# A change to a kernel

A Trainium2 kernel in raw Bass. Each change is traced through the code before it is run; then its result is given, and at the end why.

## The inputs

From the reference program:

~~~python
kernel_name = 'mk_seq_preln_d1_jaxref_r8_30cbd6'
_drawn_inputs = setup_inputs
def setup_inputs(seed: int=0):
    np.random.seed(seed)
    _w = jnp.asarray
    def _L0_attn_setup():
        import jax, jax.numpy as jnp
        import numpy as np
        DIM = 128
        B, N = (8, 512)
        EPS = 1e-06
        key = jax.random.key(seed)
        k1, k2, k3, k4 = jax.random.split(key, 4)
        x = jax.random.normal(k1, (B, N, DIM), dtype=jnp.float32)
        s = 1.0 / np.sqrt(DIM)
        W_qkv = jax.random.uniform(k2, (3 * DIM, DIM), jnp.float32, -s, s)
        W_out = jax.random.uniform(k3, (DIM, DIM), jnp.float32, -s, s)
        b_out = jax.random.uniform(k4, (DIM,), jnp.float32, -s, s)
        return {'x': x, 'W_qkv': W_qkv, 'W_out': W_out, 'b_out': b_out}
    _L0_attn_in = _L0_attn_setup()
    def _L0_ffn_setup():
        import math
        import jax, jax.numpy as jnp
        from jax import lax
        import numpy as np
        E = 16
        K = 2
        CF = 1.25
        key = jax.random.key(seed)
        k0, k1, k2, k3, k4 = jax.random.split(key, 5)
        B, S, D, H = (2, 256, 128, 128)
        scale = 0.02
        return {'x': jax.random.normal(k0, (B, S, D), dtype=jnp.float32), 'router_w': jax.random.normal(k1, (D, E), dtype=jnp.float32) * scale, 'gate_w': jax.random.normal(k2, (E, D, H), dtype=jnp.float32) * scale, 'up_w': jax.random.normal(k3, (E, D, H), dtype=jnp.float32) * scale, 'down_w': jax.random.normal(k4, (E, H, D), dtype=jnp.float32) * scale}
    _L0_ffn_in = _L0_ffn_setup()
    _d = {'L0_attn_x': _L0_attn_in['x'], 'L0_attn_W_qkv': _L0_attn_in['W_qkv'], 'L0_attn_W_out': _L0_attn_in['W_out'], 'L0_attn_b_out': _L0_attn_in['b_out'], 'L0_ffn_router_w': _L0_ffn_in['router_w'], 'L0_ffn_gate_w': _L0_ffn_in['gate_w'], 'L0_ffn_up_w': _L0_ffn_in['up_w'], 'L0_ffn_down_w': _L0_ffn_in['down_w']}
    _x0 = _d['L0_attn_x']
    _d['L0_attn_x'] = jax.random.normal(jax.random.fold_in(jax.random.key(seed), 1), (16, 256, 128), dtype=_x0.dtype)
    del _x0
    return _d
def setup_inputs(seed=0):
    import zlib
    import numpy as np
    out = dict(_drawn_inputs(seed))
    spreads = {}
    factors = {'L0_ffn_router_w': 8.0, 'L0_ffn_gate_w': 8.0, 'L0_ffn_up_w': 8.0, 'L0_ffn_down_w': 8.0}
    for name, (base, spread) in spreads.items():
        noise = np.random.default_rng([zlib.crc32(name.encode()), seed]).standard_normal(out[name].shape)
        drawn = base * np.exp(spread * noise) if base else spread * noise
        out[name] = jnp.asarray(drawn.astype(out[name].dtype))
    for name, factor in factors.items():
        out[name] = (out[name] * factor).astype(out[name].dtype)
    return out
~~~

## The kernel

This version passes the check below. Parts that the changes do not touch are left out, as marked.

~~~python
import concourse.bass as bass
from concourse import mybir
from concourse.alu_op_type import AluOpType as ALU
from contextlib import ExitStack
def linear_attention_moe(nc, x, w_qkv, w_out, b_out, router_w, gate_w, up_w, down_w,
                         xbuf, y2, out):
    F32, BF16 = mybir.dt.float32, mybir.dt.bfloat16
    I32, U32 = mybir.dt.int32, mybir.dt.uint32
    ACT = mybir.ActivationFunctionType
    AX = mybir.AxisListType.X
    P = 128
    NB, N, D = x.shape
    TB = N // P
    NT = NB * TB
    E = router_w.shape[1]
    K = 2
    CAP = -(-NB * N * K * 5 // (E * 4))
    BLK = 256
    A = BLK // P
    MAXB = -(-K * CAP // BLK)
    PITCH = MAXB * BLK + BLK
    SPARE = E * PITCH
    U = 4
    MINTURNS = 3
    SPARES = MINTURNS * U - CAP * K // BLK
    DROPPED = SPARE + SPARES * BLK
    MAXN = K * NB * N // BLK + E
    MAXN += -MAXN % U
    NTOK = NB * N
    W = D + 4
    FIRST, TOKEN = D, D + 1
    R = 4
    FIRSTS = (0, 1, 4, 8, 12, 16)
    MAGIC = float(0x5f3759df)
    ATT_EPS, LN_EPS = 1e-6, 1e-5
    with ExitStack() as ctx:
        def sb(name, shape, dt=F32):
            return ctx.enter_context(nc.sbuf_tensor(name, shape, dt))
        def sem(name):
            return ctx.enter_context(nc.semaphore(name))
        banks = [ctx.enter_context(nc.psum_tensor(f"bank{i}", [P, 512], F32)) for i in range(8)]
# ... lines 42 to 56 left out
        before = sb("before", [P, P], BF16)
# ... lines 58 to 76 left out
        wts = sb("wts", [P, NT, K])
        st1 = sb("st1", [P, NT, 6])
        st2 = sb("st2", [P, R, TB, 6])
        mv1 = sb("mv1", [P, NT, 2])
        rs1 = sb("rs1", [P, NT])
        nb1 = sb("nb1", [P, NT])
        nw1 = sb("nw1", [P, 3, NT])
        nw1_i = sb("nw1_i", [P, NT], I32)
        mv2 = sb("mv2", [P, R, TB, 2])
        rs2 = sb("rs2", [P, R * TB])
        nb2 = sb("nb2", [P, R * TB])
        nw2 = sb("nw2", [P, 3, R * TB])
        nw2_i = sb("nw2_i", [P, R * TB], I32)
        xn = sb("xn", [P, R, TB, D])
        xnT = sb("xnT", [P, R, N])
        qk = sb("qk", [P, R, 2 * N])
        gs = sb("gs", [P, R, 2 * D + 1])
        den = sb("den", [P, R, TB])
        zz = sb("zz", [P, R, TB])
        xf = sb("xf", [P, R, TB, W])
        xfT = sb("xfT", [P, R, N])
        lmax = sb("lmax", [P, R, TB])
        lsub = sb("lsub", [P, R, TB, E])
        ex = sb("ex", [P, R, TB, E])
# ... lines 101 to 134 left out
        second = sb("second", [P, U, A])
        dst = sb("dst", [P, U, A], U32)
        G = 4
# ... lines 138 to 143 left out
        d_spare = sem("d_spare")
        c_tail = sem("c_tail")
        c_pool = sem("c_pool")
        c_dve = sem("c_dve")
        c_w = sem("c_w")
        c_wc = sem("c_wc")
        names = ("st1 ag1 nb1 newton nb2 xn T cT QK qr qk G gT M ms O den zz xb x1 st2 ag2 xf T2 cT2 R lmax lsub ex "
                 "mx ix esum rec wraw oh s1 s2 rank rsel p1 pos psel red kept slotk slots tags").split()
        S = {n: sem("a_" + n) for n in names}
        d_sc = [sem(f"d_sc{i}") for i in range(R)]
        t_names = "cnt_ps cnt cnt2 tail more nblk cum skip done blocks eblk skipped skips tables"
        T = {n: sem("t_" + n) for n in t_names.split()}
        d_tail = sem("d_tail")
# ... lines 157 to 159 left out
        B = {n: sem("b_" + n) for n in b_names}
# ... lines 161 to 163 left out
        d_out = sem("d_out")
        def need(eng, s, n):
            if not (isinstance(n, int) and n <= 0):
                eng.wait_ge(s, n)
# ... lines 168 to 171 left out
        XQ = NT // 4
        def run(steps, order):
            for s in steps:
                for stage, lag in order:
                    if 0 <= s - lag < NB:
                        stage(s - lag)
        STEPS = range(-3, NB + 5)
        def write_tails(eng, half):
            eng.wait_ge(T["tail"], 1)
            for e in range(half, E, 2):
                r = eng.value_load(tail_i[0:1, e:e + 1], min_val=e * PITCH, max_val=e * PITCH + K * CAP)
                eng.dma_start(xbuf[bass.ds(r, BLK), :].rearrange("(p a) w -> p a w", a=A),
                              tailrows[:, :, :]).then_inc(d_tail, 16)
        @block.sync
        def _(sp):
            sp.dma_start(xs[:, 0:XQ, :], x_t[:, 0:XQ, :]).then_inc(d_x[0], 16)
            sp.dma_start(wqkv_sb[:, :, :], w_qkv.rearrange("(c p) d -> p c d", p=P)).then_inc(d_w, 16)
            sp.dma_start(wout_sb[:, :], w_out).then_inc(d_w, 16)
            sp.dma_start(rw_sb[:, :], router_w).then_inc(d_w, 16)
            sp.dma_start(brow[0:1, :], b_out.rearrange("(a d) -> a d", a=1)).then_inc(d_w, 16)
            for i in range(1, 4):
                sp.dma_start(xs[:, i * XQ:(i + 1) * XQ, :], x_t[:, i * XQ:(i + 1) * XQ, :]).then_inc(d_x[i], 16)
            sp.dma_start(gu_sb[:, 0:E, 0:D], gate_w.rearrange("e d h -> d e h")).then_inc(d_gu, 16)
            sp.dma_start(gu_sb[:, 0:E, D:2 * D], up_w.rearrange("e d h -> d e h")).then_inc(d_gu, 16)
            sp.dma_start(dn_sb[:, 0:E, :], down_w.rearrange("e h d -> h e d")).then_inc(d_dn, 16)
            sp.wait_ge(c_pool, 2)
            sp.wait_ge(c_tail, 2)
            for i in range(SPARES):
                sp.dma_start(xbuf[SPARE + i * BLK:SPARE + (i + 1) * BLK, :].rearrange("(p a) w -> p a w", a=A),
                             tailrows[:, :, :]).then_inc(d_spare, 16)
            sp.dma_start(y2.rearrange("(p r) d -> p r d", p=P),
                         zeros[:, :].unsqueeze(1).to_broadcast([P, K * NTOK // P, D])).then_inc(d_zero, 16)
            write_tails(sp, 0)
            sp.wait_ge(T["tables"], 1)
            turns = sp.value_load(turns_i[0:1, 0:1], min_val=0, max_val=MAXN // U - MINTURNS) + MINTURNS
            sp.wait_ge(d_spare, 16 * SPARES)
            sp.wait_ge(d_tail, 16 * E)
            for i in range(4):
                sp.wait_ge(d_sc[i], 4 * NT * K)
            def load(b, u, again):
                if again:
                    sp.wait_ge(B["xeT_ps"], b - U + 1)
                    sp.wait_ge(B["dst"], b - U + 1)
                    r = sp.value_load(row_i[0:1, bass.ds(b, 1)], min_val=0, max_val=DROPPED - BLK)
                else:
                    r = sp.value_load(row_i[0:1, b:b + 1], min_val=0, max_val=DROPPED - BLK)
                sp.dma_start(xe[:, u, :, :].rearrange("p a w -> p (a w)"),
                             xbuf[bass.ds(r, BLK), :].rearrange("(p a) w -> p (a w)", a=A)).then_inc(d_xe[u], 16)
            for u in range(U):
                load(u, u, False)
            with sp.Fori(1, turns) as i:
                for u in range(U):
                    load(U * i + u, u, True)
            sp.wait_ge(y_all, 1)
            for g in range(NT // G):
                sp.dma_start(yg[:, 0, G * g:G * g + G, :], y2_t[:, G * g:G * g + G, :]).then_inc(d_yg[g], 16)
            for g in range(NT // G):
                sp.wait_ge(f_out, G * (g + 1))
                sp.dma_start(out_t[:, G * g:G * g + G, :], xa[:, G * g:G * g + G, :]).then_inc(d_out, 16)
            sp.wait_ge(d_out, 16 * (NT // G))
        @block.gpsimd
        def _(pool):
            nc.gpsimd.memset(zeros[:, :], 0.0).then_inc(c_pool, 1)
            nc.gpsimd.memset(tailrows[:, :, :], 0.0).then_inc(c_pool, 1)
            nc.gpsimd.memset(ident[:, :], 0.0).then_inc(c_pool, 1)
            nc.gpsimd.memset(tri_f[:, :], 1.0).then_inc(c_pool, 1)
            nc.gpsimd.iota(iota_i[:, 0, :], pattern=[[1, E]], base=0, channel_multiplier=0).then_inc(c_pool, 1)
            nc.gpsimd.iota(iota_i[:, 1, :], pattern=[[PITCH, E]], base=0, channel_multiplier=0).then_inc(c_pool, 1)
            nc.gpsimd.iota(tok_i[:, :], pattern=[[P, NT]], base=0, channel_multiplier=1).then_inc(c_pool, 1)
            nc.gpsimd.iota(blk_i[:, :], pattern=[[1, MAXN]], base=0, channel_multiplier=0).then_inc(c_pool, 1)
            nc.gpsimd.iota(steps_i[:, :], pattern=[[BLK, MAXB]], base=0, channel_multiplier=0).then_inc(c_pool, 1)
            pool.wait_ge(c_pool, 9)
            nc.gpsimd.memset(tailrows[:, :, FIRST:FIRST + 1], -1.0).then_inc(c_tail, 1)
            nc.gpsimd.memset(tailrows[:, :, TOKEN:TOKEN + 1], float(K * NTOK)).then_inc(c_tail, 1)
            nc.gpsimd.affine_select(out=ident[:, :], in_=ident[:, :], compare_op=ALU.not_equal, fill=1.0,
                                    base=0, pattern=[[-1, P]], channel_multiplier=1).then_inc(c_pool, 1)
            nc.gpsimd.affine_select(out=tri_f[:, :], in_=tri_f[:, :], compare_op=ALU.is_gt, fill=0.0,
                                    base=0, pattern=[[1, P]], channel_multiplier=-1).then_inc(c_pool, 1)
            def scatter_rows(c):
                def stage(g):
                    if c == 0:
                        pool.wait_ge(S["slots"], g + 1)
                        pool.wait_ge(S["tags"], g + 1)
                    j = c // K
                    col = (TB * g + j) * K + c % K
                    nc.gpsimd.indirect_dma_start(
                        out=xbuf, out_offset=bass.IndirectOffsetOnAxis(ap=slots[:, col:col + 1], axis=0),
                        in_=xf[:, g % R, j, :], in_offset=None,
                        bounds_check=SPARE - 1, oob_is_err=False).then_inc(d_sc[g % R], 16)
                return stage
            run(STEPS, [(scatter_rows(c), 3) for c in range(TB * K)])
            pool.wait_ge(T["tables"], 1)
            turns = pool.value_load(turns_i[0:1, 0:1], min_val=0, max_val=MAXN // U - MINTURNS) + MINTURNS
            pool.wait_ge(d_zero, 16)
            def scatter(b, u):
                pool.wait_ge(B["dst"], b + 1)
                pool.sem_inc(B["seen_ye"], 1)
                pool.wait_ge(B["ye"], b + 1)
                pool.sem_inc(B["seen_ye"], 1)
                for a in range(A):
                    nc.gpsimd.indirect_dma_start(
                        out=y2, out_offset=bass.IndirectOffsetOnAxis(ap=dst[:, u, a:a + 1], axis=0),
                        in_=ye[:, u, a, :], in_offset=None,
                        bounds_check=K * NTOK - 1, oob_is_err=False).then_inc(d_ye[u], 16)
            with pool.Fori(0, turns) as i:
                for u in range(U):
                    scatter(U * i + u, u)
            for u in range(U):
                pool.wait_ge(d_ye[u], 16 * A * turns)
                pool.sem_inc(B["seen_ye"], 1)
            pool.sem_inc(y_all, 1)
        @block.scalar
        def _(act):
# ... lines 285 to 291 left out
            def cast(name, src, g, out, psum):
                act.wait_ge(S[src], g + 1)
                nc.scalar.activation(out, psum, ACT.Copy).then_inc(S[name], 1)
            def xn_of(q):
                act.wait_ge(S["nb1"], next(c for c in range(1, len(FIRSTS)) if q < FIRSTS[c]))
                for j in range(TB):
                    t = TB * q + j
                    ins = nc.scalar.activation(xn[:, q % R, j, :], xs[:, t, :], ACT.Identity,
                                               bias=nb1[:, t:t + 1], scale=rs1[:, t:t + 1])
                ins.then_inc(S["xn"], 1)
            def xnT_copy(q):
                cast("cT", "T", q, xnT[:, q % R, :], banks[0][:, 0:N])
            def relu(q):
                act.wait_ge(S["QK"], q + 1)
                nc.scalar.activation(qk[:, q % R, :], banks[1][:, :], ACT.Relu).then_inc(S["qr"], 1)
            def relu_eps(q):
                act.wait_ge(S["qr"], q + 1)
                nc.scalar.activation(qk[:, q % R, :], qk[:, q % R, :], ACT.Identity, bias=eps_col[:, :]).then_inc(S["qk"], 1)
            def g_copy(q):
                cast("gT", "G", q, gs[:, q % R, 0:D + 1], banks[2][:, 0:D + 1])
            def m_copy(q):
                cast("ms", "M", q, gs[:, q % R, D + 1:], banks[3][:, 0:D])
            def xf_of(g):
                act.wait_ge(S["nb2"], g + 1)
                if g >= R:
                    act.wait_ge(d_sc[g % R], 16 * TB * K * (g // R))
                for j in range(TB):
                    r = g % R * TB + j
                    ins = nc.scalar.activation(xf[:, g % R, j, 0:D], xa[:, TB * g + j, :], ACT.Identity,
                                               bias=nb2[:, r:r + 1], scale=rs2[:, r:r + 1])
                ins.then_inc(S["xf"], 1)
            def xfT_copy(g):
                cast("cT2", "T2", g, xfT[:, g % R, :], banks[5][:, 0:N])
            def exponent(g):
                act.wait_ge(S["lsub"], g + 1)
                nc.scalar.activation(ex[:, g % R, :, :], lsub[:, g % R, :, :], ACT.Exp).then_inc(S["ex"], 1)
            def tags(g):
                act.wait_ge(S["ix"], g + 1)
                nc.scalar.activation(xf[:, g % R, :, FIRST], tix[:, g % R, :, 0], ACT.Copy)
                nc.scalar.activation(xf[:, g % R, :, TOKEN], tok_f[:, TB * g:TB * g + TB], ACT.Copy).then_inc(S["tags"], 1)
            act.wait_ge(c_dve, 16)
            run(STEPS, [(xfT_copy, 3), (g_copy, 1), (relu, 0), (m_copy, 1), (exponent, 3), (relu_eps, 0), (xnT_copy, -1),
                        (tags, 3), (xf_of, 2), (xn_of, -3)])
            write_tails(act, 1)
            act.wait_ge(T["tables"], 1)
            turns = act.value_load(turns_i[0:1, 0:1], min_val=0, max_val=MAXN // U - MINTURNS) + MINTURNS
            def xeT_copy(b, u):
                act.wait_ge(B["xeT_ps"], b + 1)
                nc.scalar.activation(xeT[:, u % 2, :], banks[u % 2][:, 0:A * P], ACT.Copy).then_inc(B["xeT"], 1)
            def silu(b, u):
                act.wait_ge(B["gu_ps"], b + 1)
                nc.scalar.activation(sg[:, u % 2, :], banks[2 + u % 2][:, 0:A * P], ACT.Silu).then_inc(B["sg"], 1)
            def y_copy(b, u, turn):
                act.wait_ge(B["y_ps"], b + 1)
                if turn is not None:
                    act.wait_ge(d_ye[u], 16 * A * turn)
                nc.scalar.activation(ye[:, u, :, :], banks[4 + u % 2][:, 0:A * D].rearrange("p (a d) -> p a d", a=A),
                                     ACT.Copy).then_inc(B["ye"], 1)
# ... lines 350 to 357 left out
            y_copy(1, 1, None)
            def turn(i, first):
                for u in range(U):
                    xeT_copy(U * i + u, u)
                    silu(U * i + u - 1, (u - 1) % U)
                    y_copy(U * i + u - 2, (u - 2) % U, i if u >= 2 else None if first else i - 1)
# ... lines 364 to 368 left out
            y_copy(U * turns - 1, U - 1, turns - 1)
            act.wait_ge(y_all, 1)
            for g in range(NT // G):
                act.dma_start(yg[:, 1, G * g:G * g + G, :], y2_t[:, NT + G * g:NT + G * g + G, :]).then_inc(d_yg[g], 16)
        @block.vector
        def _(dve):
            dve.wait_ge(c_pool, 11)
            nc.vector.tensor_copy(before[:, :], tri_f[:, :]).then_inc(c_dve, 1)
            nc.vector.memset(ones_bf[:, :], 1.0).then_inc(c_dve, 1)
            nc.vector.memset(ones_row[:, :], 1.0).then_inc(c_dve, 1)
            nc.vector.memset(ones_col[:, :], 1.0).then_inc(c_dve, 1)
            nc.vector.memset(eps_col[:, :], ATT_EPS).then_inc(c_dve, 1)
            nc.vector.tensor_copy(iota_e[:, :], iota_i[:, 0, :]).then_inc(c_dve, 1)
            nc.vector.tensor_copy(base_e[:, :], iota_i[:, 1, :]).then_inc(c_dve, 1)
            nc.vector.tensor_copy(tok_f[:, :], tok_i[:, :]).then_inc(c_dve, 1)
            nc.vector.tensor_copy(blk_f[:, :], blk_i[:, :]).then_inc(c_dve, 1)
            nc.vector.tensor_scalar(blkrow_f[:, :], blk_i[:, :], float(BLK), None, ALU.mult).then_inc(c_dve, 1)
            nc.vector.memset(xf[:, :, :, W - 2:W], 0.0).then_inc(c_dve, 1)
            nc.vector.tensor_copy(steps_f[:, :], steps_i[:, :]).then_inc(c_dve, 1)
            nc.vector.memset(seen[:, 0, 0, :, :], 0.0).then_inc(c_dve, 1)
            nc.vector.memset(gu_sb[:, E, :], 0.0).then_inc(c_dve, 1)
            nc.vector.memset(dn_sb[:, E, :], 0.0).then_inc(c_dve, 1)
            nc.vector.memset(onesE[:, :], 1.0).then_inc(c_dve, 1)
            dve.wait_ge(c_dve, 16)
            dve.wait_ge(c_wc, 1)
            newtons = 0
            def newton(mv, nw, nw_i, rs, c):
                ve, a, b, y = nw[:, 0, c], nw[:, 1, c], nw[:, 2, c], rs[:, c]
                ops = [lambda: nc.vector.tensor_scalar(ve, mv, LN_EPS, None, ALU.add),
                       lambda: nc.vector.tensor_scalar(nw_i[:, c], ve.bitcast(I32), 1, None, ALU.logical_shift_right),
                       lambda: nc.vector.tensor_scalar(y.bitcast(I32), nw_i[:, c], -1.0, MAGIC, ALU.mult, ALU.add)]
                for _ in range(3):
                    ops += [lambda: nc.vector.tensor_tensor(a, y, y, ALU.mult),
                            lambda: nc.vector.scalar_tensor_tensor(out=b, in0=a, scalar=-0.5, in1=ve, op0=ALU.mult, op1=ALU.mult),
                            lambda: nc.vector.scalar_tensor_tensor(out=y, in0=b, scalar=1.5, in1=y, op0=ALU.add, op1=ALU.mult)]
                return ops
            after = {}
            def newton_step(chain, op):
                nonlocal newtons
                need(dve, S["newton"], after.get(chain, 0))
                op().then_inc(S["newton"], 1)
                newtons += 1
                after[chain] = newtons
            def first_layernorm(c):
                t0, t1 = TB * FIRSTS[c], TB * FIRSTS[c + 1]
                for i in range(4):
                    if t0 <= i * XQ < t1 or i == t0 // XQ:
                        dve.wait_ge(d_x[i], 16)
                for t in range(t0, t1):
                    ins = nc.vector.bn_stats(st1[:, t, :], xs[:, t, :])
                ins.then_inc(S["st1"], 1)
                dve.wait_ge(S["st1"], c + 1)
                for t in range(t0, t1):
                    ins = nc.vector.bn_aggr(mv1[:, t, :], st1[:, t, :])
                ins.then_inc(S["ag1"], 1)
                dve.wait_ge(S["ag1"], c + 1)
                for op in newton(mv1[:, t0:t1, 1], nw1, nw1_i, rs1, slice(t0, t1)):
                    newton_step(("first", c), op)
                dve.wait_ge(S["newton"], newtons)
                nc.vector.scalar_tensor_tensor(out=nb1[:, t0:t1], in0=mv1[:, t0:t1, 0], scalar=-1.0, in1=rs1[:, t0:t1],
                                               op0=ALU.mult, op1=ALU.mult).then_inc(S["nb1"], 1)
            def second_deviation(k):
                def stage(g):
                    if k == 0:
                        dve.wait_ge(S["ag2"], g + 1)
                    r = g % R
                    newton_step(("second", g), newton(mv2[:, r, :, 1], nw2, nw2_i, rs2, slice(r * TB, r * TB + TB))[k])
                return stage
            def nb_of(g):
                r = g % R
                dve.wait_ge(S["newton"], after["second", g])
                nc.vector.scalar_tensor_tensor(out=nb2[:, r * TB:r * TB + TB], in0=mv2[:, r, :, 0], scalar=-1.0,
                                               in1=rs2[:, r * TB:r * TB + TB], op0=ALU.mult, op1=ALU.mult).then_inc(S["nb2"], 1)
            def add_bias(c):
                dve.wait_ge(d_x[c], 16)
                nc.vector.tensor_tensor(xa[:, c * XQ:(c + 1) * XQ, :], xs[:, c * XQ:(c + 1) * XQ, :],
                                        bias_bc[:, :].unsqueeze(1).to_broadcast([P, XQ, D]), ALU.add).then_inc(S["xb"], 1)
            def attention_sums(q):
                return banks[4][:, 0:TB * (D + 1)].rearrange("p (t d) -> p t d", t=TB)
            def den_of(q):
                dve.wait_ge(S["O"], q + 1)
                nc.vector.tensor_scalar(den[:, q % R, :], attention_sums(q)[:, :, 0], ATT_EPS, None, ALU.add).then_inc(S["den"], 1)
            def zz_of(q):
                dve.wait_ge(S["den"], q + 1)
                nc.vector.reciprocal(zz[:, q % R, :], den[:, q % R, :]).then_inc(S["zz"], 1)
            def x1_of(q):
                dve.wait_ge(S["zz"], q + 1)
                if q % (NB // 4) == 0:
                    dve.wait_ge(S["xb"], q // (NB // 4) + 1)
                for j in range(TB):
                    t = TB * q + j
                    ins = nc.vector.scalar_tensor_tensor(out=xa[:, t, :], in0=attention_sums(q)[:, j, 1:], scalar=zz[:, q % R, j:j + 1],
                                                         in1=xa[:, t, :], op0=ALU.mult, op1=ALU.add)
                ins.then_inc(S["x1"], 1)
            def st2_of(q):
                dve.wait_ge(S["x1"], q + 1)
                for j in range(TB):
                    ins = nc.vector.bn_stats(st2[:, q % R, j, :], xa[:, TB * q + j, :])
                ins.then_inc(S["st2"], 1)
            def ag2_of(q):
                dve.wait_ge(S["st2"], q + 1)
                for j in range(TB):
                    ins = nc.vector.bn_aggr(mv2[:, q % R, j, :], st2[:, q % R, j, :])
                ins.then_inc(S["ag2"], 1)
            def logits():
                return banks[6][:, 0:TB * E].rearrange("p (t e) -> p t e", t=TB)
            def lmax_of(g):
                dve.wait_ge(S["R"], g + 1)
                nc.vector.reduce_max(lmax[:, g % R, :], logits(), AX).then_inc(S["lmax"], 1)
            def lsub_of(g):
                dve.wait_ge(S["lmax"], g + 1)
                nc.vector.tensor_tensor(lsub[:, g % R, :, :], logits(), lmax[:, g % R, :].unsqueeze(2).to_broadcast([P, TB, E]),
                                        ALU.subtract).then_inc(S["lsub"], 1)
            def top_of(g):
                dve.wait_ge(S["ex"], g + 1)
                for j in range(TB):
                    ins = nc.vector.max(top[:, g % R, j, :], ex[:, g % R, j, :])
                ins.then_inc(S["mx"], 1)
            def index_of(g):
                dve.wait_ge(S["mx"], g + 1)
                for j in range(TB):
                    ins = nc.vector.max_index(tix[:, g % R, j, :], top[:, g % R, j, :], ex[:, g % R, j, :])
                ins.then_inc(S["ix"], 1)
            def esum_of(g):
                nc.vector.reduce_sum(esum[:, g % R, :], ex[:, g % R, :, :], AX).then_inc(S["esum"], 1)
            def rsum_of(g):
                dve.wait_ge(S["esum"], g + 1)
                nc.vector.reciprocal(rsum[:, g % R, :], esum[:, g % R, :]).then_inc(S["rec"], 1)
            def wraw_of(g):
                dve.wait_ge(S["rec"], g + 1)
                nc.vector.tensor_tensor(wraw[:, g % R, :, :], top[:, g % R, :, 0:K],
                                        rsum[:, g % R, :].unsqueeze(2).to_broadcast([P, TB, K]), ALU.mult).then_inc(S["wraw"], 1)
            def onehot_of(g):
                dve.wait_ge(S["ix"], g + 1)
                nc.vector.tensor_tensor(oh[:, TB * g:TB * g + TB, :, :],
                                        iota_e[:, :].unsqueeze(1).unsqueeze(1).to_broadcast([P, TB, K, E]),
                                        tix[:, g % R, :, 0:K].unsqueeze(3).to_broadcast([P, TB, K, E]),
                                        ALU.is_equal).then_inc(S["oh"], 1)
            def seen_first(g):
                dve.wait_ge(S["oh"], g + 1)
                need(dve, S["s2"], g)
                nc.vector.tensor_tensor(seen[:, g % R, 1, :, :], seen[:, g % R, 0, :, :], oh[:, TB * g, :, :],
                                        ALU.add).then_inc(S["s1"], 1)
            def seen_second(g):
                dve.wait_ge(S["s1"], g + 1)
                nc.vector.tensor_tensor(seen[:, (g + 1) % R, 0, :, :], seen[:, g % R, 1, :, :], oh[:, TB * g + 1, :, :],
                                        ALU.add).then_inc(S["s2"], 1)
            def place(g):
                dve.wait_ge(S["rank"], g + 1)
                rk = banks[7][:, 0:TB * K * E].rearrange("p (t k e) -> p t k e", t=TB, k=K)
                nc.vector.tensor_tensor(sel[:, g % R, 0, :, :, :], rk, oh[:, TB * g:TB * g + TB, :, :], ALU.mult).then_inc(S["rsel"], 1)
                nc.vector.scalar_tensor_tensor(out=p1[:, g % R, :, :], in0=rk[:, :, 1, :], scalar=float(CAP),
                                               in1=base_e[:, :].unsqueeze(1).to_broadcast([P, TB, E]),
                                               op0=ALU.min, op1=ALU.add).then_inc(S["p1"], 1)
                dve.wait_ge(S["p1"], g + 1)
                nc.vector.scalar_tensor_tensor(out=pos[:, g % R, :, :], in0=rk[:, :, 0, :], scalar=float(CAP),
                                               in1=p1[:, g % R, :, :], op0=ALU.min, op1=ALU.add).then_inc(S["pos"], 1)
            def psel_of(g):
                dve.wait_ge(S["pos"], g + 1)
                nc.vector.tensor_tensor(sel[:, g % R, 1, :, :, :], pos[:, g % R, :, :].unsqueeze(2).to_broadcast([P, TB, K, E]),
                                        oh[:, TB * g:TB * g + TB, :, :], ALU.mult).then_inc(S["psel"], 1)
            def red_of(g):
                dve.wait_ge(S["rsel"], g + 1)
                dve.wait_ge(S["psel"], g + 1)
                nc.vector.reduce_sum(rank_slot[:, g % R, :, :, :], sel[:, g % R, :, :, :, :], AX).then_inc(S["red"], 1)
            def kept_of(g):
                dve.wait_ge(S["red"], g + 1)
                nc.vector.tensor_scalar(kept[:, TB * g:TB * g + TB, :], rank_slot[:, g % R, 0, :, :], float(CAP), None,
                                        ALU.is_lt).then_inc(S["kept"], 1)
            def slotk_of(g):
                dve.wait_ge(S["kept"], g + 1)
                nc.vector.scalar_tensor_tensor(out=slotk[:, g % R, :, :], in0=rank_slot[:, g % R, 1, :, :], scalar=float(-DROPPED),
                                               in1=kept[:, TB * g:TB * g + TB, :], op0=ALU.add, op1=ALU.mult).then_inc(S["slotk"], 1)
            def slots_of(g):
                dve.wait_ge(S["slotk"], g + 1)
                nc.vector.tensor_scalar(slots[:, TB * K * g:TB * K * (g + 1)],
                                        slotk[:, g % R, :, :].rearrange("p t k -> p (t k)"), float(DROPPED), None,
                                        ALU.add).then_inc(S["slots"], 1)
            def wts_of(g):
                dve.wait_ge(S["wraw"], g + 1)
                nc.vector.tensor_tensor(wts[:, TB * g:TB * g + TB, :], wraw[:, g % R, :, :], kept[:, TB * g:TB * g + TB, :], ALU.mult)
            first_layernorm(0)
            first_layernorm(1)
            n = [second_deviation(k) for k in range(12)]
            order = [(n[3], 2), (seen_second, 4), (n[4], 2), (lmax_of, 3), (n[5], 2), (lsub_of, 3), (n[6], 2), (esum_of, 4),
                     (n[7], 2), (rsum_of, 4), (n[8], 2), (wraw_of, 4), (top_of, 3), (n[9], 2), (wts_of, 4), (index_of, 3),
                     (n[10], 2), (onehot_of, 3), (n[11], 2), (seen_first, 3), (nb_of, 2), (den_of, 1), (zz_of, 1),
                     (x1_of, 1), (place, 3), (st2_of, 1), (psel_of, 3), (ag2_of, 1), (red_of, 3), (kept_of, 3),
                     (slotk_of, 3), (n[0], 1), (slots_of, 3), (n[1], 1), (n[2], 1)]
            early = {-2: (0, None), -1: (1, 2), 0: (None, 3), 1: (2, None), 2: (3, 4)}
            for s in STEPS:
                bias, firsts = early.get(s, (None, None))
                if bias is not None:
                    add_bias(bias)
                if firsts is not None:
                    first_layernorm(firsts)
                run([s], order)
            dve.wait_ge(T["cnt_ps"], 1)
            nc.vector.tensor_scalar(cnt[:, :], banks[7][:, 0:E], float(CAP), None, ALU.min).then_inc(T["cnt"], 1)
            dve.wait_ge(T["cnt"], 1)
            nc.vector.scalar_tensor_tensor(out=cnt2[:, :], in0=banks[7][:, E:2 * E], scalar=float(CAP), in1=cnt[:, :],
                                           op0=ALU.min, op1=ALU.add).then_inc(T["cnt2"], 1)
            dve.wait_ge(T["cnt2"], 1)
            nc.vector.tensor_tensor(tail_i[:, :], cnt2[:, :], base_e[:, :], ALU.add).then_inc(T["tail"], 1)
            nc.vector.tensor_tensor(more[:, :, :], cnt2[:, :].unsqueeze(2).to_broadcast([P, E, MAXB]),
                                    steps_f[:, :].unsqueeze(1).to_broadcast([P, E, MAXB]), ALU.is_gt).then_inc(T["more"], 1)
            dve.wait_ge(T["more"], 1)
            nc.vector.reduce_sum(nblk[:, :], more[:, :, :], AX).then_inc(T["nblk"], 1)
            dve.wait_ge(T["nblk"], 1)
            nc.vector.tensor_tensor_scan(cum[:, :], onesE[:, :], nblk[:, :], 0.0, ALU.mult, ALU.add).then_inc(T["cum"], 1)
            dve.wait_ge(T["cum"], 1)
            nc.vector.tensor_tensor(done[:, :, :], cum[:, :].unsqueeze(1).to_broadcast([P, MAXN, E]),
                                    blk_f[:, :].unsqueeze(2).to_broadcast([P, MAXN, E]), ALU.is_le).then_inc(T["done"], 1)
            nc.vector.tensor_scalar(skip[:, :], nblk[:, :], float(-BLK), float(PITCH), ALU.mult, ALU.add).then_inc(T["skip"], 1)
            nc.vector.tensor_scalar(blocks[:, :], cum[:, E - 1:E], float(MINTURNS * U), None, ALU.max).then_inc(T["blocks"], 1)
            dve.wait_ge(T["done"], 1)
            nc.vector.reduce_sum(eblk[:, :], done[:, :, :], AX).then_inc(T["eblk"], 1)
# ... lines 586 to 588 left out
            nc.vector.tensor_tensor(skipped[:, :, :], done[:, :, :], skip[:, :].unsqueeze(1).to_broadcast([P, MAXN, E]),
                                    ALU.mult).then_inc(T["skipped"], 1)
            dve.wait_ge(T["skipped"], 1)
            nc.vector.reduce_sum(skips[:, :], skipped[:, :, :], AX).then_inc(T["skips"], 1)
# ... lines 593 to 598 left out
            def weights(b, u, again):
                e = dve.value_load(exp_i[0:1, bass.ds(b, 1)] if again else exp_i[0:1, b:b + 1], min_val=0, max_val=E)
                if again or u >= 2:
                    dve.wait_ge(B["gu_ps"], b - 1)
                    if again:
                        dve.sem_inc(B["seen_gu"], 1)
                nc.vector.tensor_copy(guw[:, u % 2, :], gu_sb[:, bass.ds(e, 1), :].rearrange("p o h -> p (o h)")).then_inc(B["guw"], 1)
# ... lines 606 to 617 left out
            def hidden(b, u):
                dve.wait_ge(B["sg"], b + 1)
                nc.vector.tensor_tensor(hT[:, u % 2, :], sg[:, u % 2, :], banks[2 + u % 2][:, A * P:2 * A * P],
                                        ALU.mult).then_inc(B["hT"], 1)
            dve.wait_ge(d_gu, 32)
            for u in range(U):
# ... lines 624 to 633 left out
            def first_choice(j):
                if j % G == 0:
                    dve.wait_ge(d_yg[j // G], 16 * K)
                nc.vector.scalar_tensor_tensor(out=ysum[:, j % 4, :], in0=yg[:, 0, j, :], scalar=wts[:, j, 0:1],
                                               in1=xa[:, j, :], op0=ALU.mult, op1=ALU.add).then_inc(f_sum, 1)
            def second_choice(j):
                dve.wait_ge(f_sum, j + 1)
                nc.vector.scalar_tensor_tensor(out=xa[:, j, :], in0=yg[:, 1, j, :], scalar=wts[:, j, 1:2],
                                               in1=ysum[:, j % 4, :], op0=ALU.mult, op1=ALU.add).then_inc(f_out, 1)
            for j in range(0, NT, 2):
                first_choice(j)
                first_choice(j + 1)
                second_choice(j)
                second_choice(j + 1)
        @block.tensor
        def _(pe):
            mm = nc.tensor.matmul
            pe.wait_ge(c_pool, 10)
            pe.wait_ge(c_dve, 3)
            pe.wait_ge(d_w, 64)
            nc.tensor.transpose(banks[0][:, 0:D], wqkv_sb[:, 0, :], ident[:, :])
            nc.tensor.transpose(banks[0][:, D:2 * D], wqkv_sb[:, 1, :], ident[:, :])
            nc.tensor.transpose(banks[0][:, 2 * D:3 * D], wout_sb[:, :], ident[:, :])
            mm(banks[0][:, 3 * D:4 * D], ones_row[:, :], brow[:, :], start=True, stop=True).then_inc(c_w, 1)
# ... lines 658 to 660 left out
            pe.wait_ge(c_wc, 2)
            def rank_of(g):
                pe.wait_ge(S["s1"], g + 1)
                need(pe, S["rsel"], g)
                need(pe, S["pos"], g)
                r = banks[7][:, 0:TB * K * E]
                mm(r, before[:, :], oh[:, TB * g:TB * g + TB, :, :].rearrange("p t k e -> p (t k e)"), start=True, stop=False)
                mm(r, ones_bf[:, :], seen[:, g % R, :, :, :].rearrange("p t k e -> p (t k e)"), start=False, stop=True).then_inc(S["rank"], 1)
            def transposes(bank, src, name):
                for j in range(TB):
                    ins = nc.tensor.transpose(banks[bank][:, j * P:(j + 1) * P], src(j), ident[:, :])
                ins.then_inc(S[name], 1)
            def xn_transposed(q):
                pe.wait_ge(S["xn"], q + 1)
                need(pe, S["cT"], q)
                transposes(0, lambda j: xn[:, q % R, j, :], "T")
            def qk_of(q):
                pe.wait_ge(S["cT"], q + 1)
                need(pe, S["qr"], q)
                for j in range(TB):
                    mm(banks[1][:, N + j * D:N + (j + 1) * D], xnT[:, q % R, j * P:(j + 1) * P], wkT[:, :], start=True, stop=True)
                mm(banks[1][:, 0:N], wqT[:, :], xnT[:, q % R, :], start=True, stop=True).then_inc(S["QK"], 1)
            def g_of(q):
                pe.wait_ge(S["qk"], q + 1)
                need(pe, S["gT"], q)
                k = qk[:, q % R, N:].rearrange("p (t d) -> p t d", t=TB)
# ... lines 687 to 690 left out
                ins.then_inc(S["G"], 1)
            def m_of(q):
                pe.wait_ge(S["gT"], q + 1)
                need(pe, S["ms"], q)
                mm(banks[3][:, 0:D], gs[:, q % R, 0:D], wvo[:, :], start=True, stop=True).then_inc(S["M"], 1)
            def o_of(q):
                pe.wait_ge(S["ms"], q + 1)
                need(pe, S["x1"], q)
                for j in range(TB):
                    ins = mm(banks[4][:, j * (D + 1):(j + 1) * (D + 1)], qk[:, q % R, j * P:(j + 1) * P], gs[:, q % R, D:],
                             start=True, stop=True)
                ins.then_inc(S["O"], 1)
            def xf_transposed(g):
                pe.wait_ge(S["xf"], g + 1)
                need(pe, S["cT2"], g)
                transposes(5, lambda j: xf[:, g % R, j, 0:D], "T2")
            def logits_of(g):
                pe.wait_ge(S["cT2"], g + 1)
                need(pe, S["lsub"], g)
                for j in range(TB):
                    ins = mm(banks[6][:, j * E:(j + 1) * E], xfT[:, g % R, j * P:(j + 1) * P], rw_sb[:, :], start=True, stop=True)
                ins.then_inc(S["R"], 1)
            run(STEPS, [(logits_of, 3), (m_of, 1), (o_of, 1), (rank_of, 3), (g_of, 0), (xf_transposed, 2), (qk_of, -1),
                        (xn_transposed, -2)])
            pe.wait_ge(S["slots"], NB)
            pe.wait_ge(S["s2"], NB)
            mm(banks[7][:, 0:K * E], ones_bf[:, :], seen[:, NB % R, 0, :, :].rearrange("p k e -> p (k e)"),
               start=True, stop=True).then_inc(T["cnt_ps"], 1)
            pe.wait_ge(T["tables"], 1)
            pe.wait_ge(d_dn, 16)
            turns = pe.value_load(turns_i[0:1, 0:1], min_val=0, max_val=MAXN // U - MINTURNS) + MINTURNS
            def transpose_in(b, u, turn):
                pe.wait_ge(d_xe[u], 16 * turn)
                if b is not None:
                    pe.wait_ge(B["xeT"], b - 1)
                for a in range(A):
                    ins = nc.tensor.transpose(banks[u % 2][:, a * P:(a + 1) * P], xe[:, u, a, 0:D], ident[:, :])
                ins.then_inc(B["xeT_ps"], 1)
# ... lines 729 to 764 left out
_INS = ['L0_attn_x', 'L0_attn_W_qkv', 'L0_attn_W_out', 'L0_attn_b_out', 'L0_ffn_router_w',
        'L0_ffn_gate_w', 'L0_ffn_up_w', 'L0_ffn_down_w']
def kernel(**inputs):
# ... lines 768 to 773 left out
    for name in _INS:
        a = _np.ascontiguousarray(inputs[name])
        arrays[f"in_{name}_dram"] = a
        args.append(nc.dram_tensor(f"in_{name}_dram", a.shape, _mybir.dt.from_np(a.dtype), kind="ExternalInput").ap())
    f32 = _mybir.dt.float32
    D = inputs['L0_attn_x'].shape[-1]
    E, CAPK, BLK = inputs['L0_ffn_router_w'].shape[1], 1280, 256
    T = inputs['L0_attn_x'].shape[0] * inputs['L0_attn_x'].shape[1]
    rows = E * (CAPK + BLK) + 7 * BLK
    xbuf = nc.dram_tensor("expert_rows", (rows, D + 4), f32).ap()
    y2 = nc.dram_tensor("expert_results", (2 * T, D), f32).ap()
    out = nc.dram_tensor("out_0_dram", tuple(inputs['L0_attn_x'].shape), f32, kind="ExternalOutput").ap()
# ... lines 786 to 789 left out
~~~

## The check

Each version is built for the chip and then run in the instruction-level simulator with its race detector on. The run must end, and the outputs must be finite and agree with the reference within bounds. A version can fail by a data race, a semaphore race, a deadlock, NaN or inf, wrong values, a read of memory that it has not written, or a refusal by the build. The simulator fills memory that was never written with NaN and refuses most reads of bytes that still belong to an earlier tile.

## Change 1, to the kernel above

~~~diff
--- before.py
+++ after.py
@@ -29,9 +29,8 @@
     NTOK = NB * N
     W = D + 4
     FIRST, TOKEN = D, D + 1
-    R = 4
+    R = 6
     FIRSTS = (0, 1, 4, 8, 12, 16)
-    MAGIC = float(0x5f3759df)
     ATT_EPS, LN_EPS = 1e-6, 1e-5
     with ExitStack() as ctx:
         def sb(name, shape, dt=F32):
@@ -80,13 +79,12 @@
         mv1 = sb("mv1", [P, NT, 2])
         rs1 = sb("rs1", [P, NT])
         nb1 = sb("nb1", [P, NT])
-        nw1 = sb("nw1", [P, 3, NT])
-        nw1_i = sb("nw1_i", [P, NT], I32)
+        ve1 = sb("ve1", [P, NT])
         mv2 = sb("mv2", [P, R, TB, 2])
         rs2 = sb("rs2", [P, R * TB])
         nb2 = sb("nb2", [P, R * TB])
-        nw2 = sb("nw2", [P, 3, R * TB])
-        nw2_i = sb("nw2_i", [P, R * TB], I32)
+        ve2 = sb("ve2", [P, R * TB])
+        minus_half = sb("minus_half", [P, NT])
         xn = sb("xn", [P, R, TB, D])
         xnT = sb("xnT", [P, R, N])
         qk = sb("qk", [P, R, 2 * N])
@@ -147,7 +145,7 @@
         c_dve = sem("c_dve")
         c_w = sem("c_w")
         c_wc = sem("c_wc")
-        names = ("st1 ag1 nb1 newton nb2 xn T cT QK qr qk G gT M ms O den zz xb x1 st2 ag2 xf T2 cT2 R lmax lsub ex "
+        names = ("st1 ag1 nb1 ve1 rs1 ve2 rs2 nb2 xn T cT QK qr qk G gT M ms O den zz xb x1 st2 ag2 xf T2 cT2 R lmax lsub ex "
                  "mx ix esum rec wraw oh s1 s2 rank rsel p1 pos psel red kept slotk slots tags").split()
         S = {n: sem("a_" + n) for n in names}
         d_sc = [sem(f"d_sc{i}") for i in range(R)]
@@ -175,7 +173,9 @@
                 for stage, lag in order:
                     if 0 <= s - lag < NB:
                         stage(s - lag)
-        STEPS = range(-3, NB + 5)
+        STEPS = range(-1, NB + 7)
+        EARLY_FIRSTS = {-1: (0, 1), 1: (2,), 2: (3,), 4: (4,)}
+        EARLY_BIAS = {0: (0,), 2: (1,), 3: (2,), 4: (3,)}
         def write_tails(eng, half):
             eng.wait_ge(T["tail"], 1)
             for e in range(half, E, 2):
@@ -235,18 +235,31 @@
             nc.gpsimd.memset(tailrows[:, :, :], 0.0).then_inc(c_pool, 1)
             nc.gpsimd.memset(ident[:, :], 0.0).then_inc(c_pool, 1)
             nc.gpsimd.memset(tri_f[:, :], 1.0).then_inc(c_pool, 1)
+            nc.gpsimd.memset(minus_half[:, :], -0.5).then_inc(c_pool, 1)
             nc.gpsimd.iota(iota_i[:, 0, :], pattern=[[1, E]], base=0, channel_multiplier=0).then_inc(c_pool, 1)
             nc.gpsimd.iota(iota_i[:, 1, :], pattern=[[PITCH, E]], base=0, channel_multiplier=0).then_inc(c_pool, 1)
             nc.gpsimd.iota(tok_i[:, :], pattern=[[P, NT]], base=0, channel_multiplier=1).then_inc(c_pool, 1)
             nc.gpsimd.iota(blk_i[:, :], pattern=[[1, MAXN]], base=0, channel_multiplier=0).then_inc(c_pool, 1)
             nc.gpsimd.iota(steps_i[:, :], pattern=[[BLK, MAXB]], base=0, channel_multiplier=0).then_inc(c_pool, 1)
-            pool.wait_ge(c_pool, 9)
+            pool.wait_ge(c_pool, 10)
             nc.gpsimd.memset(tailrows[:, :, FIRST:FIRST + 1], -1.0).then_inc(c_tail, 1)
             nc.gpsimd.memset(tailrows[:, :, TOKEN:TOKEN + 1], float(K * NTOK)).then_inc(c_tail, 1)
             nc.gpsimd.affine_select(out=ident[:, :], in_=ident[:, :], compare_op=ALU.not_equal, fill=1.0,
                                     base=0, pattern=[[-1, P]], channel_multiplier=1).then_inc(c_pool, 1)
             nc.gpsimd.affine_select(out=tri_f[:, :], in_=tri_f[:, :], compare_op=ALU.is_gt, fill=0.0,
                                     base=0, pattern=[[1, P]], channel_multiplier=-1).then_inc(c_pool, 1)
+            def deviations(mv, ve, rs, names, count, c):
+                nc.gpsimd.tensor_scalar(ve[:, c], mv, LN_EPS, None, ALU.add).then_inc(S[names[0]], 1)
+                pool.wait_ge(S[names[0]], count)
+                nc.gpsimd.tensor_tensor(rs[:, c], ve[:, c], minus_half[:, c], ALU.pow).then_inc(S[names[1]], 1)
+            def first_deviations(c):
+                t0, t1 = TB * FIRSTS[c], TB * FIRSTS[c + 1]
+                pool.wait_ge(S["ag1"], c + 1)
+                deviations(mv1[:, t0:t1, 1], ve1, rs1, ("ve1", "rs1"), c + 1, slice(t0, t1))
+            def deviations_of(g):
+                pool.wait_ge(S["ag2"], g + 1)
+                r = g % R
+                deviations(mv2[:, r, :, 1], ve2, rs2, ("ve2", "rs2"), g + 1, slice(r * TB, r * TB + TB))
             def scatter_rows(c):
                 def stage(g):
                     if c == 0:
@@ -259,7 +272,10 @@
                         in_=xf[:, g % R, j, :], in_offset=None,
                         bounds_check=SPARE - 1, oob_is_err=False).then_inc(d_sc[g % R], 16)
                 return stage
-            run(STEPS, [(scatter_rows(c), 3) for c in range(TB * K)])
+            for s in STEPS:
+                for c in EARLY_FIRSTS.get(s, ()):
+                    first_deviations(c)
+                run([s], [(scatter_rows(0), 6), (deviations_of, 3)] + [(scatter_rows(c), 6) for c in range(1, TB * K)])
             pool.wait_ge(T["tables"], 1)
             turns = pool.value_load(turns_i[0:1, 0:1], min_val=0, max_val=MAXN // U - MINTURNS) + MINTURNS
             pool.wait_ge(d_zero, 16)
@@ -330,8 +346,8 @@
                 nc.scalar.activation(xf[:, g % R, :, FIRST], tix[:, g % R, :, 0], ACT.Copy)
                 nc.scalar.activation(xf[:, g % R, :, TOKEN], tok_f[:, TB * g:TB * g + TB], ACT.Copy).then_inc(S["tags"], 1)
             act.wait_ge(c_dve, 16)
-            run(STEPS, [(xfT_copy, 3), (g_copy, 1), (relu, 0), (m_copy, 1), (exponent, 3), (relu_eps, 0), (xnT_copy, -1),
-                        (tags, 3), (xf_of, 2), (xn_of, -3)])
+            run(STEPS, [(xn_of, -1), (relu, 1), (m_copy, 2), (relu_eps, 1), (exponent, 4), (xnT_copy, 0), (xf_of, 3), (g_copy, 1),
+                        (xfT_copy, 3), (tags, 4)])
             write_tails(act, 1)
             act.wait_ge(T["tables"], 1)
             turns = act.value_load(turns_i[0:1, 0:1], min_val=0, max_val=MAXN // U - MINTURNS) + MINTURNS
@@ -372,7 +388,7 @@
                 act.dma_start(yg[:, 1, G * g:G * g + G, :], y2_t[:, NT + G * g:NT + G * g + G, :]).then_inc(d_yg[g], 16)
         @block.vector
         def _(dve):
-            dve.wait_ge(c_pool, 11)
+            dve.wait_ge(c_pool, 12)
             nc.vector.tensor_copy(before[:, :], tri_f[:, :]).then_inc(c_dve, 1)
             nc.vector.memset(ones_bf[:, :], 1.0).then_inc(c_dve, 1)
             nc.vector.memset(ones_row[:, :], 1.0).then_inc(c_dve, 1)
@@ -391,25 +407,7 @@
             nc.vector.memset(onesE[:, :], 1.0).then_inc(c_dve, 1)
             dve.wait_ge(c_dve, 16)
             dve.wait_ge(c_wc, 1)
-            newtons = 0
-            def newton(mv, nw, nw_i, rs, c):
-                ve, a, b, y = nw[:, 0, c], nw[:, 1, c], nw[:, 2, c], rs[:, c]
-                ops = [lambda: nc.vector.tensor_scalar(ve, mv, LN_EPS, None, ALU.add),
-                       lambda: nc.vector.tensor_scalar(nw_i[:, c], ve.bitcast(I32), 1, None, ALU.logical_shift_right),
-                       lambda: nc.vector.tensor_scalar(y.bitcast(I32), nw_i[:, c], -1.0, MAGIC, ALU.mult, ALU.add)]
-                for _ in range(3):
-                    ops += [lambda: nc.vector.tensor_tensor(a, y, y, ALU.mult),
-                            lambda: nc.vector.scalar_tensor_tensor(out=b, in0=a, scalar=-0.5, in1=ve, op0=ALU.mult, op1=ALU.mult),
-                            lambda: nc.vector.scalar_tensor_tensor(out=y, in0=b, scalar=1.5, in1=y, op0=ALU.add, op1=ALU.mult)]
-                return ops
-            after = {}
-            def newton_step(chain, op):
-                nonlocal newtons
-                need(dve, S["newton"], after.get(chain, 0))
-                op().then_inc(S["newton"], 1)
-                newtons += 1
-                after[chain] = newtons
-            def first_layernorm(c):
+            def first_moments(c):
                 t0, t1 = TB * FIRSTS[c], TB * FIRSTS[c + 1]
                 for i in range(4):
                     if t0 <= i * XQ < t1 or i == t0 // XQ:
@@ -421,22 +419,14 @@
                 for t in range(t0, t1):
                     ins = nc.vector.bn_aggr(mv1[:, t, :], st1[:, t, :])
                 ins.then_inc(S["ag1"], 1)
-                dve.wait_ge(S["ag1"], c + 1)
-                for op in newton(mv1[:, t0:t1, 1], nw1, nw1_i, rs1, slice(t0, t1)):
-                    newton_step(("first", c), op)
-                dve.wait_ge(S["newton"], newtons)
+            def first_offsets(c):
+                t0, t1 = TB * FIRSTS[c], TB * FIRSTS[c + 1]
+                dve.wait_ge(S["rs1"], c + 1)
                 nc.vector.scalar_tensor_tensor(out=nb1[:, t0:t1], in0=mv1[:, t0:t1, 0], scalar=-1.0, in1=rs1[:, t0:t1],
                                                op0=ALU.mult, op1=ALU.mult).then_inc(S["nb1"], 1)
-            def second_deviation(k):
-                def stage(g):
-                    if k == 0:
-                        dve.wait_ge(S["ag2"], g + 1)
-                    r = g % R
-                    newton_step(("second", g), newton(mv2[:, r, :, 1], nw2, nw2_i, rs2, slice(r * TB, r * TB + TB))[k])
-                return stage
             def nb_of(g):
                 r = g % R
-                dve.wait_ge(S["newton"], after["second", g])
+                dve.wait_ge(S["rs2"], g + 1)
                 nc.vector.scalar_tensor_tensor(out=nb2[:, r * TB:r * TB + TB], in0=mv2[:, r, :, 0], scalar=-1.0,
                                                in1=rs2[:, r * TB:r * TB + TB], op0=ALU.mult, op1=ALU.mult).then_inc(S["nb2"], 1)
             def add_bias(c):
@@ -547,22 +537,17 @@
             def wts_of(g):
                 dve.wait_ge(S["wraw"], g + 1)
                 nc.vector.tensor_tensor(wts[:, TB * g:TB * g + TB, :], wraw[:, g % R, :, :], kept[:, TB * g:TB * g + TB, :], ALU.mult)
-            first_layernorm(0)
-            first_layernorm(1)
-            n = [second_deviation(k) for k in range(12)]
-            order = [(n[3], 2), (seen_second, 4), (n[4], 2), (lmax_of, 3), (n[5], 2), (lsub_of, 3), (n[6], 2), (esum_of, 4),
-                     (n[7], 2), (rsum_of, 4), (n[8], 2), (wraw_of, 4), (top_of, 3), (n[9], 2), (wts_of, 4), (index_of, 3),
-                     (n[10], 2), (onehot_of, 3), (n[11], 2), (seen_first, 3), (nb_of, 2), (den_of, 1), (zz_of, 1),
-                     (x1_of, 1), (place, 3), (st2_of, 1), (psel_of, 3), (ag2_of, 1), (red_of, 3), (kept_of, 3),
-                     (slotk_of, 3), (n[0], 1), (slots_of, 3), (n[1], 1), (n[2], 1)]
-            early = {-2: (0, None), -1: (1, 2), 0: (None, 3), 1: (2, None), 2: (3, 4)}
             for s in STEPS:
-                bias, firsts = early.get(s, (None, None))
-                if bias is not None:
-                    add_bias(bias)
-                if firsts is not None:
-                    first_layernorm(firsts)
-                run([s], order)
+                for c in EARLY_BIAS.get(s, ()):
+                    add_bias(c)
+                for c in EARLY_FIRSTS.get(s, ()):
+                    first_moments(c)
+                for c in EARLY_FIRSTS.get(s, ()):
+                    first_offsets(c)
+                run([s], [(ag2_of, 3), (place, 5), (seen_second, 5), (esum_of, 5), (psel_of, 5), (rsum_of, 5), (red_of, 5),
+                          (wraw_of, 5), (kept_of, 5), (slotk_of, 5), (wts_of, 5), (slots_of, 5), (lmax_of, 4),
+                          (nb_of, 3), (lsub_of, 4), (den_of, 2), (top_of, 4), (zz_of, 2), (index_of, 4),
+                          (x1_of, 2), (onehot_of, 4), (seen_first, 4), (st2_of, 2)])
             dve.wait_ge(T["cnt_ps"], 1)
             nc.vector.tensor_scalar(cnt[:, :], banks[7][:, 0:E], float(CAP), None, ALU.min).then_inc(T["cnt"], 1)
             dve.wait_ge(T["cnt"], 1)
@@ -648,7 +633,7 @@
         @block.tensor
         def _(pe):
             mm = nc.tensor.matmul
-            pe.wait_ge(c_pool, 10)
+            pe.wait_ge(c_pool, 11)
             pe.wait_ge(c_dve, 3)
             pe.wait_ge(d_w, 64)
             nc.tensor.transpose(banks[0][:, 0:D], wqkv_sb[:, 0, :], ident[:, :])
@@ -710,8 +695,8 @@
                 for j in range(TB):
                     ins = mm(banks[6][:, j * E:(j + 1) * E], xfT[:, g % R, j * P:(j + 1) * P], rw_sb[:, :], start=True, stop=True)
                 ins.then_inc(S["R"], 1)
-            run(STEPS, [(logits_of, 3), (m_of, 1), (o_of, 1), (rank_of, 3), (g_of, 0), (xf_transposed, 2), (qk_of, -1),
-                        (xn_transposed, -2)])
+            run(STEPS, [(rank_of, 5), (qk_of, 1), (m_of, 2), (logits_of, 4), (xn_transposed, 0), (o_of, 2), (g_of, 1),
+                        (xf_transposed, 3)])
             pe.wait_ge(S["slots"], NB)
             pe.wait_ge(S["s2"], NB)
             mm(banks[7][:, 0:K * E], ones_bf[:, :], seen[:, NB % R, 0, :, :].rearrange("p k e -> p (k e)"),
~~~

### Trace

1. The hunks in order.
 - Constants: `R` 4 to 6, `MAGIC` removed.
 - Tiles: `nw1`, `nw1_i`, `nw2`, `nw2_i` go; `ve1`, `ve2`, `minus_half` come.
 - Semaphores: `newton` goes; `ve1 rs1 ve2 rs2` come. `d_sc` is sized by `R`.
 - Schedule: `STEPS` becomes -1..22; `EARLY_FIRSTS`, `EARLY_BIAS` are added.
 - Pool: memset of `minus_half`, `c_pool` wait 10, deviation stages with `ALU.pow`, scatters at lag 6.
 - ACT: new order. DVE: `c_pool` wait 12, Newton removed, moments and offsets split, new order. PE: `c_pool` wait 11, new order.

2. Ring size, with its users. NB = 4096/256 = 16 groups, N = 256, TB = 2, NT = 32, K = 2. Slots are `g % 6`: slots 0 to 3 serve three groups each (0,6,12; 1,7,13; 2,8,14; 3,9,15), slots 4 and 5 serve two (4,10; 5,11). `seen` closes: `seen_second(15)` writes slot 16 % 6 = 4, and the final count matmul reads `seen[:, NB % R, 0]`, slot 4.

3. `c_pool` counts. There are now five memsets and five iotas, 10 increments, then two affine_selects, 12. The pool wait of 10 covers `minus_half` before any pow. The DVE wait of 12 covers both selects; the PE wait of 11 covers `ident`, the eleventh.

4. New operands. `deviations` adds LN_EPS from `mv` into `ve[:, c]`, waits on its own semaphore, then raises to `minus_half[:, c]`. First chunks have widths 2, 6, 8, 8, 8; the second has width 2 in columns r*2..r*2+2, at most 12, inside the 32 columns of `minus_half`. All are SBUF tiles, so the PSUM ban on GpSimd does not bite. The Trainium skill does not list pow for that engine; nothing printed speaks against it.

5. Removed waits. The Newton waits ordered `rs` before `nb`. Now `first_offsets` waits `S["rs1"] >= c + 1`, and `nb_of` waits `S["rs2"] >= g + 1`. Pool waits `ag1`/`ag2` before reading `mv`. ACT reads `rs1`/`rs2`, now written by Pool, only after `nb1`/`nb2`, which DVE signals after having waited on `rs`. The chain is complete.

6. Does the new issue order close a cycle? First trips: at s = -1 DVE runs moments 0 and 1, Pool the two deviations, DVE the offsets, ACT `xn_of(0)` (nb1 >= 1). At s = 0 PE runs `xn_transposed(0)`, ACT `xnT_copy(0)`, and `xn_of(1)` needs nb1 >= 2, already given.
 A middle step s: PE starts with `rank_of(s-5)`, which needs `s1` from DVE step s-1; `qk_of(s-1)` needs `cT` from ACT step s-1; `m_of(s-2)` needs `gT` from step s-1; `logits_of(s-4)` needs `cT2` from step s-1. ACT `relu` and `m_copy` follow. `o_of(s-2)` needs that `ms` and x1(s-3) from the previous step. DVE `ag2_of(s-3)` uses `st2` from step s-1, feeding Pool, then `nb_of(s-3)`, then ACT `xf_of(s-3)`, then PE `xf_transposed(s-3)`.
 `exponent(s-4)` needs `lsub`, placed before `den_of` on DVE; `top_of` needs `ex`, and the `den_of` before it needs only `O`, whose `ms` precedes `exponent` on ACT. On ACT, `g_copy(s-1)` waits G, which PE issues before `xf_transposed`; G needs `relu_eps`, earlier on ACT. No loop is found among these four.

7. Pool position. `scatter_rows(0)` at step s waits slots(s-6) from DVE step s-1 and tags(s-6) from ACT step s-2, then `deviations_of(s-3)` runs. Both are past steps. The last scatter, group 15, comes at s = 21, inside STEPS.

8. Reuse of ring slots. Does Pool overwrite `rs2` slot g % 6 while ACT still reads group g-6? Before `deviations_of(g)` at step g+3, Pool waits tags(g-3), issued by ACT after `xf_of(g-6)`. Ordered. Does `ag2_of(g)` overwrite `mv2` under Pool? DVE waited `rs2` for g-6 in `nb_of`. `xnT`: ACT waited QK of group q-6 in `relu`. `xn`: ACT waited G of q-6. `tix`: DVE waited `ex(g)`, issued after tags(g-6).
 `ex`: `exponent(g)` waits lsub(g), issued after DVE's reads of group g-6. Does the moved `esum_of`, which has no wait, see a finished `ex`? `top_of` for that group waited it one step earlier on DVE.

9. PSUM. `banks[7]` is rewritten by `rank_of(g)` after rsel >= g and pos >= g; `banks[4]` after x1 >= q; `banks[6]` after lsub >= g; `banks[0]` after cT >= q; `banks[5]` after cT2 >= g. None of these depends on R.

10. `d_sc`. The writer is `.then_inc(d_sc[g % R], 16)`, four scatters per group (`TB * K`), so 64 per group. Inside ACT the wait is `d_sc[g % R] >= 16 * TB * K * (g // R)`: for g = 6, 64 on slot 0, given by group 0; for g = 15, 128 on slot 3, given by groups 3 and 9. That reader follows R.

11. Another reader of `d_sc` is on the sync queue, untouched by the diff: `for i in range(4): sp.wait_ge(d_sc[i], 4 * NT * K)`. The threshold is 4*32*2 = 256. With R = 4 each slot served 4 groups, 4*64 = 256, exact. With R = 6, slots 0 to 3 serve 3 groups: 3*64 = 192. Can any other line raise `d_sc`? The printed increments are only in `scatter_rows`, once per group and column; a DMA increments by 16 in all, and no later scatter exists. Slots 4 and 5 end at 128 and are not waited here at all.

12. What follows. `sp` gets past `T["tables"]`, `d_spare` and `d_tail`, then stands at `d_sc[0] >= 256` with 192. It never issues `load`, so `d_xe[u]` stays 0 and PE stops in `transpose_in` at `d_xe[u] >= 16 * turn`. ACT, DVE and Pool then wait for `xeT_ps`, `ye` and `y_all`. Nothing on any of these queues can increment `d_sc[0]` again.

13. Space. The R-sized tiles printed grow by about 7 KiB per partition for each extra slot, some 14 to 15 KiB in all. A total cannot be formed because several tiles are not printed. Semaphores grow by a handful (two more `d_sc`, three more names), a small increase.

14. Weighing. The step-ordered dependencies, slot reuse and counts close; the remaining doubt is pow on GpSimd and the space, neither of which the printed lines decide against. The stop at `d_sc[0] >= 256` holds on every schedule, before any expert block is loaded, and no race was found before it. The forecast is a hang of the sync queue, with the other engines behind it.

Verdict before the run: it deadlocks (chance of passing: 3 in 100).

### Result

The version deadlocked.

~~~text
DeadlockException: Deadlock detected!
simulate(): machine quiescent with 27 timeline(s) still parked — deadlock:
  core 0 I-1309: parked on SemWait { wait: SyncWait { sync_type: semaphore, id: 194, ant_name: Some("b_xeT_ps"), wait_mode: sem_ge_imm, wait_value: Some(1), wait_reg: None }, receive_overhead_ns: 8 }
  core 0 I-200: parked on SemWait { wait: SyncWait { sync_type: semaphore, id: 164, ant_name: Some("d_sc0"), wait_mode: sem_ge_imm, wait_value: Some(256), wait_reg: None }, receive_overhead_ns: 0 }
  core 0 I-2485: parked on SemWait { wait: SyncWait { sync_type: semaphore, id: 185, ant_name: Some("d_xe0"), wait_mode: sem_ge_imm, wait_value: Some(16), wait_reg: None }, receive_overhead_ns: 7 }
[cut]
~~~

## Trying a fix

Step 11 found this: `d_sc0` is parked at 256 and can reach only 192. The parked waits for `d_xe0` at 16 and `b_xeT_ps` at 1 follow from it; the message is cut there. The repair tried here counts each of the `R` slots by its own groups.

~~~diff
--- before.py
+++ after.py
@@ -207,6 +207,6 @@
             sp.wait_ge(d_spare, 16 * SPARES)
             sp.wait_ge(d_tail, 16 * E)
-            for i in range(4):
-                sp.wait_ge(d_sc[i], 4 * NT * K)
+            for i in range(R):
+                sp.wait_ge(d_sc[i], 16 * TB * K * len(range(i, NB, R)))
             def load(b, u, again):
                 if again:
~~~

The thresholds become 192 for slots 0 to 3 and 128 for slots 4 and 5. These sum to 1024, which is 64 scatters of 16, so every wait can end and every scatter is covered before `load` reads `xbuf`. The build and the first part evidently ran. The remaining risk is a value error from `ALU.pow` or a race in the expert part, which the hang kept from running; that part is unchanged, so passing is likely. Chance of passing: 90 in 100.

The patched version passed the check.

The run confirms that the count was the only fault the check could find here; the patched version was not run on a chip. The patch cures it. Thresholds of 192 and 128 are each slot's full total, so all 64 scatters are covered before the first `load`, with no more order than the old sync wait gave. It keeps `R = 6`, the `ALU.pow` stages and the new schedule, and gives up nothing of the change.

## Why change 1 failed

The rule comes from the code: a `wait_ge` threshold must not exceed all the increments its semaphore can receive. Before the change `4 * NT * K` happened to equal the total of each of four semaphores. Lowering the number alone would leave the sync queue without a wait on `d_sc[4]` and `d_sc[5]`, which count the scatters of groups 10 and 11 (not run); `range(R)` waits for them too.

A chip would hang too: the Trainium skill's page on debugging hangs names unsatisfiable semaphore waits as a hang cause (not run on a chip).

The trace in hindsight. The forecast before the run was right, by the real cause. Step 11 decided it, and its arithmetic holds, as do the thresholds of 64 and 128 in step 10.

Step 12 is false in "ACT, DVE and Pool then wait for `xeT_ps`, `ye` and `y_all`": none of them is parked at `y_all`. ACT's wait on it follows its last `y_copy`, and Pool only increments it. Pool's first wait inside its block loop is `pool.wait_ge(B["dst"], b + 1)`. The part about DVE and `dst` rests on left-out lines.

The passing run settles the open doubts of steps 4 and 13: the build accepted `ALU.pow` on GpSimd, its values stayed within bounds, and the space sufficed. No second fault was named.

To carry over. When a ring depth such as `R` changes and per-slot semaphores are indexed by it, recompute every final wait on those semaphores, including ones on queues that the diff leaves untouched, and check that the loop over slots covers the new number.
